# A change to a kernel

A Trainium2 kernel in Tile. Each change is traced through the code before it is run; then its result is given, and at the end why.

## The inputs

From the reference program:

~~~python
kernel_name = 'mk_gps_d4_gnn_r8_0fbc34'
~~~

The reference program's inputs, by name, type and shape:

~~~text
x: float32 [1250, 512]
src: int32 [20000]
dst: int32 [20000]
L0_gnn_W: float32 [512, 512]
L0_gnn_b: float32 [512]
L0_mix_ln1_g: float32 [2, 512]
L0_mix_ln1_b: float32 [2, 512]
L0_mix_ln2_g: float32 [2, 512]
L0_mix_ln2_b: float32 [2, 512]
L0_mix_Wq: float32 [2, 512, 512]
L0_mix_bq: float32 [2, 512]
L0_mix_Wk: float32 [2, 512, 512]
L0_mix_bk: float32 [2, 512]
L0_mix_Wv: float32 [2, 512, 512]
L0_mix_bv: float32 [2, 512]
L0_mix_Wo: float32 [2, 512, 512]
L0_mix_bo: float32 [2, 512]
L0_mix_proj: float32 [2, 256, 64]
L0_mix_W1: float32 [2, 512, 2048]
L0_mix_b1: float32 [2, 2048]
L0_mix_W2: float32 [2, 2048, 512]
L0_mix_b2: float32 [2, 512]
L0_ffn_gate_w: float32 [8, 512]
L0_ffn_w1: float32 [8, 512, 128]
L0_ffn_b1: float32 [8, 128]
L0_ffn_w2: float32 [8, 128, 512]
L0_ffn_b2: float32 [8, 512]
L0_ffn_sw1: float32 [512, 512]
L0_ffn_sb1: float32 [512]
L0_ffn_sw2: float32 [512, 512]
L0_ffn_sb2: float32 [512]
L1_gnn_W_l: float32 [512, 512]
L1_gnn_b_l: float32 [512]
L1_gnn_W_r: float32 [512, 512]
L1_gnn_gamma: float32 [512]
L1_gnn_beta: float32 [512]
L1_mix_norm_w: float32 [1, 1, 512]
L1_mix_w_qkv: float32 [512, 1536]
L1_mix_mem_kv: float32 [2, 8, 64, 8]
L1_mix_w_out: float32 [512, 512]
L1_mix_b_out: float32 [512]
L1_mix_out_norm_w: float32 [1, 1, 512]
L1_ffn_gw1: float32 [512, 256]
L1_ffn_gb1: float32 [256]
L1_ffn_gw2: float32 [256, 8]
L1_ffn_gb2: float32 [8]
L1_ffn_we1: float32 [8, 512, 1024]
L1_ffn_be1: float32 [8, 1024]
L1_ffn_we2: float32 [8, 1024, 512]
L1_ffn_be2: float32 [8, 512]
L2_gnn_W1: float32 [512, 512]
L2_gnn_b1: float32 [512]
L2_gnn_W2: float32 [512, 512]
L2_gnn_b2: float32 [512]
L2_mix_Wqkv: float32 [1536, 512]
L2_mix_Wout: float32 [512, 512]
L2_mix_bout: float32 [512]
L2_ffn_gate_w: float32 [512, 8]
L2_ffn_w1: float32 [8, 512, 256]
L2_ffn_w2: float32 [8, 256, 256]
L2_ffn_w3: float32 [8, 256, 512]
L2_ffn_n1: float32 [8, 256]
L2_ffn_n2: float32 [8, 256]
L3_gnn_W: float32 [512, 512]
L3_gnn_b: float32 [512]
L3_mix_W_v: float32 [512, 512]
L3_mix_W_theta: float32 [512, 512]
L3_ffn_gate_w: float32 [8, 512]
L3_ffn_w1: float32 [8, 512, 256]
L3_ffn_b1: float32 [8, 256]
L3_ffn_w2: float32 [8, 256, 512]
L3_ffn_b2: float32 [8, 512]
~~~

## The kernel

This version passes the check below. Parts that the changes do not touch are left out, as marked.

~~~python
from contextlib import ExitStack
import concourse.bass as bass
import concourse.tile as tile
from concourse import mybir
from concourse._compat import with_exitstack
from concourse.masks import make_identity
F32 = mybir.dt.float32
F16 = mybir.dt.float16
BF16 = mybir.dt.bfloat16
I32 = mybir.dt.int32
AF = mybir.ActivationFunctionType
OP = mybir.AluOpType
AX = mybir.AxisListType
T = 1250
D = 512
P = 128
NT, TP = 10, 125
NC = D // P
CH = [(0, 500), (500, 500), (1000, 250)]
H, C = 8, 64
E = 8
NB = 256
NE = 20000
EC = NE // TP
NMEM = 8
SL = 128
# ... lines 27 to 32 stand in the diff
    ("L0_ffn_b1", 8), ("L0_ffn_sb1", 4),
    ("L1_gnn_b_l", 4), ("L1_gnn_gamma", 4), ("L1_gnn_beta", 4),
    ("L1_mix_norm_w", 4), ("L1_ffn_gb1", 2), ("L1_ffn_be1", 64),
    ("L2_gnn_b1", 4), ("L2_ffn_n1", 16), ("L2_ffn_n2", 16), ("L3_ffn_b1", 16),
# ... lines 37 to 43 left out
def gps_d4_kernel(ctx: ExitStack, tc: tile.TileContext, a: dict, out: bass.AP):
# ... lines 45 to 49 left out
    wpool = ctx.enter_context(tc.tile_pool(name="wpool", bufs=3))
    dram = ctx.enter_context(tc.tile_pool(name="dram", bufs=1, space=bass.MemoryType.DRAM))
# ... lines 52 to 75 left out
    nc.gpsimd.iota(rev, pattern=[[0, NT], [-1, E]], base=E, channel_multiplier=0,
# ... lines 77 to 80 left out
    nc.gpsimd.affine_select(tri, onesh, pattern=[[1, TP]], base=-1, channel_multiplier=-1,
                            compare_op=OP.is_ge, fill=0.0)
    upto = const.tile([TP, E, E], F32, name="upto")
    nc.gpsimd.affine_select(upto, ones[:TP, :E * E].rearrange("p (a b) -> p a b", b=E),
                            pattern=[[1, E], [-1, E]], base=0, channel_multiplier=0,
                            compare_op=OP.is_ge, fill=0.0)
    def whole(name, shape, dt, pattern, base=0, mult=0):
        t = const.tile(shape, dt, name=name)
        nc.gpsimd.iota(t, pattern=pattern, base=base, channel_multiplier=mult,
# ... lines 90 to 93 left out
    for k in range(2):
        nc.gpsimd.iota(tokid[:, 0, k, :], pattern=[[1, NT]], base=0, channel_multiplier=0,
                       allow_small_or_imprecise_dtypes=True)
        nc.gpsimd.iota(tokid[:, 1, k, :], pattern=[[0, NT]], base=0, channel_multiplier=1,
                       allow_small_or_imprecise_dtypes=True)
    ks = const.tile([TP, 15], F32, name="ks")
    loadi = const.tile([1, NLOAD], F32, name="loadi")
    for o, pattern, base in ((ks[:, 0:10], [[SL, 10]], 0), (ks[:, 10:15], [[2 * SL, 5]], SL),
                             (loadi[:, :NPAIR], [[2, NPAIR]], 0),
                             (loadi[:, NPAIR:], [[1, NLOAD - NPAIR]], 2 * NPAIR)):
        nc.gpsimd.iota(o, pattern=pattern, base=base, channel_multiplier=0,
# ... lines 105 to 115 left out
    def bank():
        return psum.tile([P, 512], F32, tag="ps", name="ps")
# ... lines 118 to 132 left out
    def fea(c):
        return slice(c * P, (c + 1) * P)
    def mm(o, pairs):
        n = len(pairs)
        for i, (l, r) in enumerate(pairs):
            nc.tensor.matmul(o, l, r, start=(i == 0), stop=(i == n - 1))
    def transposed(src):
        ps = bank()
        for c in range(NC):
            nc.tensor.transpose(ps[:, tok(c)], src[:, fea(c)], ident[:TP, :TP])
        return ps[:, :NC * TP].rearrange("p (c t) -> p c t", t=TP)
    def ln_stats(src):
# ... lines 145 to 150 left out
        nc.scalar.activation(rstd, mv[:, :, 1], AF.Sqrt, bias=eps5[:TP])
# ... lines 152 to 156 left out
    def ln_one(o, src, t):
# ... lines 158 to 161 left out
        nc.scalar.activation(mv[:, 2:3], mv[:, 1:2], AF.Sqrt, bias=eps5[:TP])
# ... lines 163 to 186 left out
    def ln_rows(pool, rows, then):
        xT = trn(pool, "xnT")
        for t in range(NT):
# ... lines 190 to 193 left out
            nc.scalar.activation(mv[:, 2:3], mv[:, 1:2], AF.Sqrt, bias=eps5[:TP])
# ... lines 195 to 205 left out
        nc.vector.tensor_tensor(dst, ps, dst, op=OP.add)
# ... lines 207 to 210 left out
    def top2(sc):
        r = []
        for i in range(2):
# ... lines 214 to 218 left out
            first = S.small.tile([TP, NT], F32, tag="first", name="first")
            nc.vector.tensor_reduce(first, eq, AX.X, OP.max)
            oh = S.small.tile([TP, NT, E], F32, tag=f"oh{i}", name=f"oh{i}")
            nc.vector.tensor_tensor(oh, rev, bc(first, E), op=OP.is_equal)
# ... lines 223 to 228 left out
    def softmax8(lg):
        m = S.small.tile([TP, NT], F32, tag="sm", name="sm")
        nc.vector.tensor_reduce(m, lg, AX.X, OP.max)
        s = S.small.tile([TP, NT, E], F32, tag="sc", name="sc")
        nc.vector.tensor_tensor(s, lg, bc(m, E), op=OP.subtract)
# ... lines 234 to 236 left out
        nc.vector.tensor_tensor(s, s, bc(m, E), op=OP.mult)
        return s
    def combine(m1, oh1, m2, oh2, soft):
        w1 = S.small.tile([TP, NT], F32, tag="w1", name="w1")
        w2 = S.small.tile([TP, NT], F32, tag="w2", name="w2")
        if soft:
            nc.vector.tensor_tensor(w2, m2, m1, op=OP.subtract)
            nc.scalar.activation(w2, w2, AF.Exp)
            nc.vector.tensor_scalar(w1, w2, 1.0, None, op0=OP.add)
            nc.vector.reciprocal(w1, w1)
            nc.vector.tensor_tensor(w2, w2, w1, op=OP.mult)
        else:
# ... lines 249 to 252 left out
            nc.vector.tensor_tensor(w1, m1, s, op=OP.mult)
            nc.vector.tensor_tensor(w2, m2, s, op=OP.mult)
        comb = S.small.tile([TP, NT, E], F32, tag="comb", name="comb")
        nc.vector.tensor_tensor(comb, oh1, bc(w1, E), op=OP.mult)
        c2 = S.small.tile([TP, NT, E], F32, tag="c2", name="c2")
        nc.vector.tensor_tensor(c2, oh2, bc(w2, E), op=OP.mult)
        nc.vector.tensor_tensor(comb, comb, c2, op=OP.add)
        return comb, w1, w2
    def place(tmp, n_, oh1, oh2, w1, w2):
        def sm(name, shape, dt=F32):
            return (S.small if name in ("r_idx", "r_w", "r_exi") else tmp).tile(shape, dt, tag=name, name=name, bufs=1)
        v = nc.vector
        m = sm("r_m", [TP, NT + 1, E], BF16)
        v.tensor_tensor(m[:, :NT, :], oh1, oh2, op=OP.add)
        v.memset(m[:, NT, :], 0.0)
        ps = bank()
# ... lines 269 to 273 left out
        rank = sm("r_rank", [TP, NT + 1, E])
        v.tensor_copy(rank, ps[:TP, :w].rearrange("p (t e) -> p t e", e=E))
        le = sm("r_le", [TP, E, 15])
        v.tensor_tensor(le, ks[:, None, :].to_broadcast([TP, E, 15]), bc(rank[:, NT, :], 15), op=OP.is_lt)
        n = sm("r_n", [TP, 2, E])
# ... lines 279 to 281 left out
        pm = sm("r_pm", [TP, 2, E, E])
        for k in range(2):
            v.tensor_tensor(pm[:, k, :, :], upto, n[:, k:k + 1, :].to_broadcast([TP, E, E]), op=OP.mult)
        end = sm("r_end", [TP, 2, E])
        v.tensor_reduce(end, pm, AX.X, OP.add)
        base = sm("r_base", [TP, 1])
        v.tensor_scalar(base, end[:, 1, E - 1:E], 2.0, 2.0 * NPAIR, op0=OP.mult, op1=OP.max)
        th = sm("r_th", [1, 2, E])
        v.tensor_scalar(th[:, 0, :], end[:1, 0, :], base[:1, :], None, op0=OP.add)
        v.tensor_scalar(th[:, 1, :], end[:1, 1, :], 2.0, None, op0=OP.mult)
        le2 = sm("r_le2", [1, NLOAD, 2 * E])
        v.tensor_tensor(le2, bc(loadi, 2 * E), th.rearrange("p k e -> p (k e)")[:, None, :]
                        .to_broadcast([1, NLOAD, 2 * E]), op=OP.is_ge)
        ex = sm("r_ex", [1, NLOAD])
        v.tensor_reduce(ex, le2, AX.X, OP.add)
# ... lines 297 to 304 stand in the diff
        v.tensor_scalar(q[:, 1, :], n[:, 1, :], 2.0 * SL, None, op0=OP.mult)
        v.tensor_tensor(q[:, 2, :], end[:, 0, :], n[:, 0, :], op=OP.subtract)
        v.scalar_tensor_tensor(q[:, 2, :], end[:, 1, :], -2.0, q[:, 2, :], op0=OP.mult, op1=OP.add)
        v.tensor_scalar(q[:, 2, :], q[:, 2, :], base, float(SL), op0=OP.add, op1=OP.mult)
        def q_(k):
            return q[:, k:k + 1, :].to_broadcast([TP, NT, E])
        single = sm("r_single", [TP, NT, E])
        v.tensor_tensor(single, rank[:, :NT, :], q_(1), op=OP.is_ge)
        v.tensor_tensor(single, single, q_(2), op=OP.mult)
        slot = sm("r_slot", [TP, NT, E])
        v.tensor_tensor(slot, rank[:, :NT, :], q_(0), op=OP.add)
        v.tensor_tensor(slot, slot, single, op=OP.add)
        own = sm("r_own", [TP, 2, NT, E])
        v.tensor_tensor(own[:, 0], oh1, slot, op=OP.mult)
        v.tensor_tensor(own[:, 1], oh2, slot, op=OP.mult)
        slf = sm("r_slf", [TP, 2, NT])
# ... lines 321 to 323 left out
        ln = sm("r_ln", [TP, 2 * NT], I32)
        v.tensor_scalar(ln, sl, SL - 1, None, op0=OP.bitwise_and)
        ti = sm("r_ti", [TP, 2 * NT], I32)
        v.tensor_scalar(ti, sl, 7, None, op0=OP.logical_shift_right)
        lnh = sm("r_lnh", [TP, 2, 2 * NT], BF16)
        v.tensor_copy(lnh[:, 0, :], ln)
        v.tensor_copy(lnh[:, 1, :], ti)
        ohl = sm("r_ohl", [TP, 2 * NT, SL], BF16)
        v.tensor_tensor(ohl, bc(lnh[:, 0, :], SL), lanes[:, None, :].to_broadcast([TP, 2 * NT, SL]), op=OP.is_equal)
        oht = sm("r_oht", [TP, 3, 2 * NT, NTI], BF16)
        v.tensor_tensor(oht[:, 0], bc(lnh[:, 1, :], NTI), lanes[:, None, :NTI].to_broadcast([TP, 2 * NT, NTI]),
                        op=OP.is_equal)
        for k in range(2):
            v.tensor_tensor(oht[:, 1 + k], oht[:, 0], bc(tokid[:, k].rearrange("p k t -> p (k t)"), NTI), op=OP.mult)
        ps = bank()
        mm(ps[:, :2 * NTI].rearrange("p (k i) -> p k i", k=2), [(ohl[:, j, :], oht[:, 1:, j, :]) for j in range(2 * NT)])
        got = sm("r_got", [SL, 2, NTI])
        v.tensor_copy(got, ps[:, :2 * NTI].rearrange("p (k i) -> p k i", k=2))
        idf = sm("r_idf", [SL, NTI])
        v.scalar_tensor_tensor(idf, got[:, 0, :], float(TP), got[:, 1, :], op0=OP.mult, op1=OP.add)
        idx = sm("r_idx", [SL, NTI], I32)
        v.tensor_copy(idx, idf)
        def weights():
            rest = sm("r_rest", [TP, 2, NT])
            v.tensor_copy(rest[:, 0, :], w1)
            v.tensor_copy(rest[:, 1, :], w2)
            piece = sm("r_piece", [TP, 3, 2, NT], BF16)
# ... lines 351 to 354 left out
            ohw = sm("r_ohw", [TP, 3, 2 * NT, NTI], BF16)
            for k in range(3):
                v.tensor_tensor(ohw[:, k], oht[:, 0], bc(piece[:, k].rearrange("p k t -> p (k t)"), NTI), op=OP.mult)
            ps = bank()
            mm(ps[:, :3 * NTI].rearrange("p (k i) -> p k i", k=3),
               [(ohl[:, j, :], ohw[:, :, j, :]) for j in range(2 * NT)])
            w = sm("r_w", [SL, NTI])
# ... lines 362 to 375 stand in the diff
            w = self.weights(e, len(self.got))
            xg = []
            for t in tiles:
                g = self.pool.tile([SL, D], F32, tag="xg", name="xg", bufs=self.bufs)
                nc.gpsimd.indirect_dma_start(g, None, self.rows,
                                             bass.IndirectOffsetOnAxis(ap=self.idx[:, t:t + 1], axis=0))
                xg.append(g)
            self.got.append((tiles, w, xg))
# ... lines 384 to 393 stand in the diff
            ps = bank()
            for c in range(NC):
# ... lines 396 to 408 stand in the diff
                                         bass.IndirectOffsetOnAxis(ap=slots[n][:, k * NT + t:k * NT + t + 1], axis=0))
            nc.vector.tensor_tensor(x[:, t, :], x[:, t, :], y, op=OP.add)
    def gate_logits(xT, gw, kc=NC):
        ps = bank()
# ... lines 413 to 420 left out
        def tile(self, xT, t):
            mm(self.ps[:TP, t * E:(t + 1) * E], [(xT[:, c, tok(t)], self.gw[:, c, :]) for c in range(self.kc)])
# ... lines 423 to 445 left out
    def ffn_unit(pool, xT, w1, w2, act, b1, finish):
        for c0, cn in CH:
            hT = pool.tile([P, NC, 500], F32, tag="hT", name="hT", bufs=2)
            for f in range(NC):
                ps = bank()
                mm(ps[:, :cn], [(w1[:, c, fea(f)], xT[:, c, c0:c0 + cn]) for c in range(NC)])
                nc.scalar.activation(hT[:, f, :cn], ps[:, :cn], act, bias=b1(f))
            for t, o in tiles_of(c0, cn):
                finish(t, hT, slice(o, o + TP), w2)
    def plain_finish(dst):
        def f(t, hT, at, w2):
            ps = bank()
            mm(ps[:TP, :], [(hT[:, k, at], w2[:, k, :]) for k in range(NC)])
# ... lines 459 to 468 left out
    adj = dram.tile([T * T + P, 1], F32, name="adj")
    class Graph:
        def __init__(self, pool, first, x):
            self.pool = pool
            self.next = 0
            nc.vector.tensor_scalar(first, x[:, 7:, :].rearrange("p t d -> p (t d)")[:, :T], 3e38, 0.0,
                                    op0=OP.is_gt, op1=OP.is_lt)
# ... lines 476 to 481 stand in the diff
            pool = self.pool
            with tc.tile_pool(name="edges", bufs=1) as ep:
                half = EC // 2
                ei = ep.tile([half, 2, 2, TP], I32, name="ei")
                for k, n in enumerate(("src", "dst")):
                    nc.sync.dma_start(ei[:, k, :, :], a[n].rearrange("(p c e) -> p c e", c=2, e=TP))
                kf = ep.tile([half, 2, TP], F32, name="kf")
                nc.vector.tensor_scalar(kf, ei[:, 0], float(T), None, op0=OP.mult)
                nc.vector.tensor_tensor(kf, kf, ei[:, 1], op=OP.add)
                self.keys = dram.tile([EC, TP], F32, name="keys")
                nc.sync.dma_start(self.keys.rearrange("(p c) e -> p (c e)", c=2), kf.rearrange("p c e -> p (c e)"))
                self.key = pool.tile([TP, EC], F32, name="key")
                ps = bank()
                for c in range(2):
                    nc.tensor.transpose(ps[:TP, c * half:(c + 1) * half], kf[:, c, :], ident[:half, :half])
                nc.vector.tensor_copy(self.key.rearrange("p (h c) -> p c h", c=2),
                                      ps[:TP, :EC].rearrange("p (c h) -> p c h", c=2))
            self.waste = pool.tile([TP, 1], F32, name="waste")
            nc.gpsimd.iota(self.waste, pattern=[[0, 1]], base=T * T, channel_multiplier=1,
                           allow_small_or_imprecise_dtypes=True)
            self.off = pool.tile([TP, EC], F32, name="off")
            nc.vector.tensor_scalar(self.off, self.key, self.waste, None, op0=OP.subtract)
            self.mask = pool.tile([TP, TP], F32, name="mask")
            nc.gpsimd.affine_select(self.mask, ones[:TP, :TP], pattern=[[1, TP]], base=0,
                                    channel_multiplier=-1, compare_op=OP.is_ge, fill=128.0)
            no = self.pool.tile([TP, TP], F32, name="no")
            nc.vector.tensor_scalar(no, z[:, :TP], 3e38, 0.0, op0=OP.is_gt, op1=OP.is_lt)
            nc.vector.tensor_tensor(self.mask, self.mask, no, op=OP.add)
        def add(self):
# ... lines 511 to 525 left out
            m = pool.tile([TP, EG], F32, tag="first", name="first", bufs=2)
# ... lines 527 to 555 left out
    def inv_sqrt_deg(deg):
        r = S.small.tile([TP, NT], F32, tag="dis", name="dis")
        nc.scalar.activation(r, deg, AF.Sqrt, bias=ones[:TP, 0:1])
# ... lines 559 to 561 left out
        ps = bank()
        mm(ps[:TP, :], [(AT[:, s, tok(d)], src[:, s, :]) for s in range(NT)])
        return ps[:TP, :]
    def gained(xT, t, ps, gb):
        g, b, k = gb
        for c in range(NC):
            if c % 2:
                nc.scalar.activation(xT[:, c, tok(t)], ps[:, c, :], AF.Identity, bias=col(b, k + c), scale=col(g, k + c))
# ... lines 570 to 572 left out
    def l0_front(pool, x0, xn, hs):
# ... lines 574 to 577 left out
        before = None
        for t in range(NT + 1):
            if t < NT:
                mv = ln_one(xn[:, t, :], x0, t)
                r = S.small.tile([TP, 2], F32, tag="r2", name="r2", bufs=4)
                nc.vector.tensor_tensor(r[:, 0:1], mv[:, 2:3], mv[:, 2:3], op=OP.mult)
                nc.scalar.activation(r[:, 1:2], mv[:, 1:2], AF.Sqrt, bias=eps5[:TP], scale=r[:, 0:1])
# ... lines 585 to 598 left out
    def l0_gnn(hs, xn):
# ... lines 600 to 602 left out
        for t in range(NT):
# ... lines 604 to 606 left out
            nc.scalar.activation(u, u, AF.Relu, scale=dis[:, t:t + 1])
# ... lines 608 to 611 left out
    def l0_attention(pool, i, xm, yT=None, aside=lambda: None):
# ... lines 613 to 619 left out
        def proj_T(w, c, c0, cn, o, b):
            ps = bank()
            mm(ps[:, :cn], [(w[:, k, fea(c)], yT[:, k, c0:c0 + cn]) for k in range(NC)])
            nc.vector.tensor_scalar(o, ps[:, :cn], col(b, 4 * i + c), NORM, op0=OP.add, op1=OP.mult)
        with tc.tile_pool(name=f"kv{i}", bufs=1) as kp:
# ... lines 625 to 655 left out
            def dashes(kT, low, t0):
                ex = kp.tile([TP, 2, 2, NB], F32, tag="ex", name="ex", bufs=7)
                ps = [bank() for _ in range(2)]
# ... lines 659 to 662 left out
                for j in range(2):
                    nc.vector.tensor_reduce(low[:, j, t0:t0 + 2], ps[j][:TP, :].rearrange("p (u m) -> p u m", u=2),
                                            AX.X, OP.max, negate=True)
                    for u in range(2):
                        nc.scalar.activation(ex[:, j, u, :], ps[j][:TP, u * NB:(u + 1) * NB], AF.Exp,
                                             bias=low[:, j, t0 + u:t0 + u + 1])
                return ex
            def weighted(c, low, half):
# ... lines 671 to 684 left out
                for j in range(2):
                    nc.scalar.activation(f[:, j, :], f[:, j, :], AF.Exp, bias=ng[:, j:j + 1], scale=-1.0)
# ... lines 687 to 690 left out
            class Context:
                def __init__(self, c, vw, ex):
                    self.c, self.vw, self.ex = c, vw, ex
                    self.ps = [bank() for _ in range(2)]
                def step(self, k):
                    for u in range(2):
                        t = 2 * k + u
                        for j in range(2):
                            nc.tensor.matmul(self.ps[j][:C + 1, :NB], self.vw[j][:, t, :], self.ex[k][:, j, u, :],
                                             start=(t == 0), stop=(t == NT - 1))
                def end(self):
# ... lines 702 to 715 left out
            for c in range(NC):
                low = S.small.tile([TP, 2, NT], F32, tag="low", name="low")
                ex = []
                for k in range(NT // 2):
                    ex.append(dashes(kT, low, 2 * k))
# ... lines 721 to 734 left out
        with tc.tile_pool(name=f"q{i}", bufs=1) as qp:
# ... lines 736 to 799 left out
    def l0_mlp(pool, i, xm):
        yT = ln_T(pool, xm, ("L0_mix_ln2_g", "L0_mix_ln2_b", 4 * i))
        add_row(xm, row_bc(a["L0_mix_b2"][i]), nc.vector)
        with tc.tile_pool(name=f"mlp{i}", bufs=1) as mp:
            for u in range(4):
                w1 = load_w(a["L0_mix_W1"][i][:, u * D:(u + 1) * D])
                w2 = load_w(a["L0_mix_W2"][i][u * D:(u + 1) * D, :])
                ffn_unit(mp, yT, w1, w2, AF.Gelu, lambda f: col("L0_mix_b1", 16 * i + 4 * u + f),
                         plain_finish(xm))
    def layer0_mixers():
# ... lines 810 to 812 left out
        with tc.tile_pool(name="l0a", bufs=1) as pool:
            xn = nat(pool, "xn")
            hs = nat(pool, "hs")
            with tc.tile_pool(name="l0n", bufs=1) as lp:
# ... lines 817 to 838 left out
    def layer0_ffn():
        with tc.tile_pool(name="l0b", bufs=1) as pool:
# ... lines 841 to 850 left out
            comb, _, _ = combine(*top2(softmax8(lg)), soft=False)
            add_row(x, row_bc(a["L0_ffn_sb2"]))
            add_expert_bias(comb, a["L0_ffn_b2"])
            for g in range(2):
                w1 = wpool.tile([P, NC, D], F32, tag="w", name="w")
                for e in range(4):
                    nc.sync.dma_start(w1[:, :, fea(e)], a["L0_ffn_w1"][4 * g + e].rearrange("(c p) f -> p c f", p=P))
                w2 = load_w(a["L0_ffn_w2"][4 * g:4 * g + 4].rearrange("e f h -> (e f) h"))
                def finish(t, hT, at, w2):
                    for e in range(4):
                        ps = bank()
                        mm(ps[:TP, :], [(hT[:, e, at], w2[:, e, :])])
                        add_scaled(ps, comb, 4 * g + e, t)
                ffn_unit(pool, xT, w1, w2, AF.Relu, lambda f: col("L0_ffn_b1", 4 * g + f), finish)
            ffn_unit(pool, xT, load_w(a["L0_ffn_sw1"]), load_w(a["L0_ffn_sw2"]), AF.Relu,
                     lambda f: col("L0_ffn_sb1", f), plain_finish(x))
    class LinearAttention:
        def __init__(self, pool, xT, scale, rs=None, mem=None):
            self.xT, self.scale, self.rs, self.mem = xT, scale, rs, mem
            self.mix = pool.tile([P, NC, D], F32, tag="mix", name="mix")
        def q_start(self, pool, t, wq):
# ... lines 872 to 880 left out
            else:
                nc.scalar.activation(q, q, AF.Exp, scale=self.rs[:, t:t + 1])
# ... lines 883 to 892 left out
        def out(self, pool, wq, use):
            before = None
            for t in range(NT + 1):
                q = self.q_start(pool, t, wq) if t < NT else None
                if before is not None:
                    use(t - 1, self.q_end(pool, before))
# ... lines 899 to 906 left out
        def v_mem(self):
# ... lines 908 to 910 left out
            for c in range(NC):
                nc.tensor.transpose(ps[:NMEM, fea(c)], mvT[:, c, :], ident)
            self.mv = S.small.tile([NMEM, D], F32, tag="mvn", name="mvn", bufs=1)
            nc.scalar.copy(self.mv, ps[:NMEM, :])
        def k_start(self, kp, c, wk, row):
            nk = T if self.mem is None else T + NMEM
            kT = kp.tile([P, T + NMEM], F32, tag="kT", name="kT", bufs=2)
            for c0, cn in CH:
                ps = bank()
                mm(ps[:, :cn], [(wk[:, k, fea(c)], self.xT[:, k, c0:c0 + cn]) for k in range(NC)])
# ... lines 921 to 928 left out
            nc.scalar.activation(kT[:, :nk], kT[:, :nk], AF.Exp, bias=m[:, 0:1], accum_out=m[:, 1:2])
            nc.vector.reciprocal(m[:, 1:2], m[:, 1:2])
            if self.scale != 1.0:
                nc.vector.tensor_scalar(m[:, 1:2], m[:, 1:2], self.scale, None, op0=OP.mult)
            return kT, m
        def k_end(self, kp, c, kT, m, v, wo):
            kn = kp.tile([TP, NT, P], F32, tag="kn", name="kn", bufs=1)
            for t0 in range(0, NT, 4):
                k = min(4, NT - t0)
                ps = bank()
                for j in range(k):
                    nc.tensor.transpose(ps[:TP, fea(j)], kT[:, tok(t0 + j)], ident)
                copy(kn[:, t0:t0 + k, :], ps[:TP, :k * P].rearrange("p (t d) -> p t d", d=P))
            pairs = [(v[:, t, fea(c)], kn[:, t, :]) for t in range(NT)]
            if self.mem is not None:
# ... lines 944 to 947 left out
                pairs.append((self.mv[:, fea(c)], km))
# ... lines 949 to 958 left out
        def keys(self, kp, wk, row, v, wo):
            last = None
            for c in range(NC):
                k = self.k_start(kp, c, wk, row)
                if c:
                    self.k_end(kp, c - 1, *last, v, wo)
                last = k
            self.k_end(kp, NC - 1, *last, v, wo)
    SQD = 512.0 ** 0.5
    def layer1_mixers():
        scales = dram.tile([T, 1], F32, name="scales")
        with tc.tile_pool(name="l1x", bufs=1) as pool:
# ... lines 971 to 984 left out
            for t in range(NT):
                mv = ln_one(xn[:, t, :], x, t)
                n = S.small.tile([TP, 1], F32, tag="norm", name="norm", bufs=3)
                nc.scalar.activation(n, mv[:, 1:2], AF.Sqrt, scale=float(D))
# ... lines 989 to 996 left out
            with tc.tile_pool(name="l1k", bufs=1) as kp:
# ... lines 998 to 1003 left out
            for f in range(NC):
                for c0, cn in CH:
                    ps = bank()
                    mm(ps[:, :cn], [(xn[:, s, fea(f)], AT[:, s, c0:c0 + cn]) for s in range(NT)])
                    nc.vector.tensor_tensor(mT[:, f, c0:c0 + cn], ps[:, :cn], inv_in[:, c0:c0 + cn], op=OP.mult)
            hT = pool.tile([P, NC, T], F32, tag="n1", name="hT")
            for f in range(NC):
                st = S.small.tile([P, 5, 6], F32, tag="bst", name="bst")
                for c0, cn in CH:
                    ps = bank()
                    mm(ps[:, :cn], [(wr[:, c, fea(f)], xnT[:, c, c0:c0 + cn]) for c in range(NC)]
                       + [(wl[:, c, fea(f)], mT[:, c, c0:c0 + cn]) for c in range(NC)])
                    nc.scalar.activation(hT[:, f, c0:c0 + cn], ps[:, :cn], AF.Identity, bias=col("L1_gnn_b_l", f))
                    for k in range(c0 // 250, (c0 + cn) // 250):
                        nc.vector.bn_stats(st[:, k, :], hT[:, f, k * 250:(k + 1) * 250])
# ... lines 1019 to 1021 left out
                nc.scalar.activation(g[:, 0:1], mv[:, 1:2], AF.Sqrt, bias=eps5)
# ... lines 1023 to 1026 left out
                nc.scalar.activation(hT[:, f, :], hT[:, f, :], AF.Relu, bias=g[:, 1:2], scale=g[:, 0:1])
# ... lines 1028 to 1030 left out
            def turned_back(t):
                ps = bank()
                for c in range(NC):
                    nc.tensor.transpose(ps[:TP, fea(c)], hT[:, c, tok(t)], ident)
                add_to(x[:, t, :], ps[:TP, :])
            def use(t, rows):
                y = op.tile([TP, D], F32, tag="y", name="y", bufs=3)
                nc.vector.tensor_tensor(y, rows, b[:TP, :], op=OP.add)
                z = S.small.tile([TP, D], F32, tag="z", name="z")
                n = S.small.tile([TP, 1], F32, tag="norm", name="norm", bufs=3)
                nc.scalar.activation(z, y, AF.Square, accum_out=n)
                nc.scalar.activation(n, n, AF.Sqrt)
                nc.vector.tensor_scalar(n, n, 1e-12, None, op0=OP.max)
                nc.vector.reciprocal(n, n)
                nc.vector.scalar_tensor_tensor(y, y, n, ow[:TP, :], op0=OP.mult, op1=OP.mult)
                nc.gpsimd.tensor_tensor(x[:, t, :], x[:, t, :], y, op=OP.add)
                turned_back(t)
            with tc.tile_pool(name="l1o", bufs=1) as op:
                att.out(op, wq, use)
    def layer1_ffn():
        KH = 8
        rows = dram.tile([T, D], F32, name="rows1")
        with tc.tile_pool(name="l1o", bufs=1) as op:
            c0 = COL["L1_ffn_be1"]
            late = []
            def weights(e, n):
# ... lines 1057 to 1061 left out
                b1 = op.tile([P, KH], F32, tag="b1", name="b1", bufs=3)
                nc.sync.dma_start(b1, a["cols"][:, bass.ds(e * KH + c0, KH)])
# ... lines 1064 to 1066 left out
                return w[0:2], b1, w[2:4]
            with tc.tile_pool(name="l1b", bufs=1) as pool:
# ... lines 1069 to 1072 left out
                def then(xT, t):
                    for q0, cn in CH:
                        if q0 + cn != (t + 1) * TP:
                            continue
                        for f in range(2):
                            ps = bank()
                            mm(ps[:, :cn], [(w[:, c, fea(f)], xT[:, c, q0:q0 + cn]) for c in range(NC)])
                            nc.scalar.activation(gT[:, f, q0:q0 + cn], ps[:, :cn], AF.Relu, bias=col("L1_ffn_gb1", f))
                        for t, _ in tiles_of(q0, cn):
# ... lines 1082 to 1087 left out
                idx, exi, slot_weights = place(pool, 0, oh1, oh2, cw1, cw2)
                experts = Experts(op, rows, idx, exi, weights, ahead=1, bufs=5)
                experts.start()
                wsl = slot_weights()
# ... lines 1092 to 1109 stand in the diff
            xnT = trn(pool, "xnT")
            wv, wk = (load_w(a["L2_mix_Wqkv"][:, k * D:(k + 1) * D]) for k in (2, 1))
            wo = load_w(a["L2_mix_Wout"])
# ... lines 1113 to 1119 stand in the diff
            row = S.small.tile([P, D], F32, tag="bias", name="bias", bufs=1)
            r1, r2 = row_bc(a["L2_mix_bout"]), row_bc(a["L2_gnn_b2"])
            nc.gpsimd.tensor_tensor(row, r1, r2, op=OP.add)
            add_row(x, row)
            wq = load_w(a["L2_mix_Wqkv"][:, :D])
            w1, w2 = load_w(a["L2_gnn_W1"]), load_w(a["L2_gnn_W2"])
            with tc.tile_pool(name="l2k", bufs=1) as kp:
                att.keys(kp, wk, None, v, wo)
            with tc.tile_pool(name="l2o", bufs=1) as op:
                att.out(op, wq, lambda t, rows: add_to(x[:, t, :], rows))
            sT = pool.tile([P, NC, T], F32, tag="n2", name="sT")
            for f in range(NC):
                for c0, cn in CH:
                    ps = bank()
                    mm(ps[:, :cn], [(xn[:, s, fea(f)], AT[:, s, c0:c0 + cn]) for s in range(NT)])
                    nc.vector.tensor_tensor(sT[:, f, c0:c0 + cn], ps[:, :cn], xnT[:, f, c0:c0 + cn], op=OP.add)
            with tc.tile_pool(name="l2g", bufs=1) as gp:
                ffn_unit(gp, sT, w1, w2, AF.Relu, lambda f: col("L2_gnn_b1", f), plain_finish(x))
    def rsqrt(pool, v, tag):
# ... lines 1139 to 1141 left out
        nc.vector.tensor_scalar(h.bitcast(I32), v.bitcast(I32), 1, None, op0=OP.logical_shift_right)
        nc.vector.tensor_scalar(r.bitcast(I32), h.bitcast(I32), -1.0, float(0x5f3759df), op0=OP.mult, op1=OP.add)
        for _ in range(3):
            nc.vector.tensor_tensor(h, r, r, op=OP.mult)
            nc.vector.tensor_tensor(h, h, v, op=OP.mult)
            nc.vector.tensor_scalar(h, h, -0.5, 1.5, op0=OP.mult, op1=OP.add)
            nc.vector.tensor_tensor(r, r, h, op=OP.mult)
# ... lines 1149 to 1156 stand in the diff
                n = op.tile([P, 2], F32, tag=tag, name=tag, bufs=4)
                nc.sync.dma_start(n, a["cols"][:, bass.ds(e * 2 + COL[name], 2)])
                return n
            class Half:
# ... lines 1161 to 1168 left out
            def weights1(e, n):
                w1 = half1().rearrange("p (c n) -> p c n", c=NC)
                nc.sync.dma_start(w1, a["L2_ffn_w1"][bass.ds(e, 1), :, :].rearrange("o (c p) h -> p (o c) h", p=P))
                return w1
            with tc.tile_pool(name="l2b", bufs=1) as pool:
# ... lines 1174 to 1177 left out
                idx, exi, slot_weights = place(pool, 1, oh1, oh2, cw1, cw2)
                experts = Experts(op, rows, idx, exi, weights1)
                experts.start()
                wsl = slot_weights()
            with tc.tile_pool(name="l2e", bufs=1) as pool:
                def expert(i):
                    return nc.sync.value_load(exi[0:1, i:i + 1], min_val=0, max_val=E - 1)
                def square(h, ss):
                    z = pool.tile([SL, DH], F32, tag="z", name="z", bufs=2)
                    nc.scalar.activation(z, h, AF.Square, accum_out=ss)
                def turned(h, r, o, n):
                    ps = bank()
                    for j in range(n):
                        nc.vector.tensor_scalar(h[:, o + j, :], h[:, o + j, :], r[:, o + j:o + j + 1], None, op0=OP.mult)
                        for k in range(2):
                            nc.tensor.transpose(ps[:, (k * n + j) * SL:(k * n + j + 1) * SL], h[:, o + j, fea(k)], ident)
                    return ps[:, :2 * n * SL].rearrange("p (k s) -> p k s", k=2)
                class Group:
                    def __init__(self, loads):
                        self.loads = loads
                    def means(self, ss, tag):
                        nc.vector.tensor_scalar(ss, ss, 1.0 / DH, 1e-6, op0=OP.mult, op1=OP.add)
                        return rsqrt(pool, ss, tag)
                    def first(self, source):
                        self.h1 = pool.tile([SL, GT, DH], F32, tag="h1", name="h1", bufs=2)
                        ss = pool.tile([SL, GT], F32, tag="s1", name="s1", bufs=2)
                        self.at, o = [], 0
                        for _ in self.loads:
                            tiles, w1, xg = next(source)
                            n = len(tiles)
                            xgT = by_feature(pool, xg)
                            ps = bank()
                            for j in range(n):
                                mm(ps[:, j * DH:(j + 1) * DH], [(xgT[:, c, j * SL:(j + 1) * SL], w1[:, c, :]) for c in range(NC)])
                            nc.scalar.activation(self.h1[:, o:o + n, :], ps[:, :n * DH].rearrange("p (j d) -> p j d", d=DH),
                                                 AF.Gelu)
                            for j in range(o, o + n):
                                square(self.h1[:, j, :], ss[:, j:j + 1])
                            self.at.append((o, tiles))
                            o += n
                        self.r1 = self.means(ss, "r1")
                    def second(self):
                        self.h1T = pool.tile([P, 2, GT * SL], F32, tag="h1T", name="h1T", bufs=2)
                        self.h2 = pool.tile([SL, GT, DH], F32, tag="h2", name="h2", bufs=2)
                        ss = pool.tile([SL, GT], F32, tag="s2", name="s2", bufs=2)
                        for i, (o, tiles) in zip(self.loads, self.at):
                            n = len(tiles)
                            e = expert(i)
                            w2 = op.tile([P, 2, DH], F32, tag="w2", name="w2", bufs=4)
                            nc.sync.dma_start(w2, a["L2_ffn_w2"][bass.ds(e, 1), :, :].rearrange("o (c p) h -> p (o c) h", p=P))
                            n1 = cols_of(e, "L2_ffn_n1", "n1")
                            pt = turned(self.h1, self.r1, o, n)
                            for k in range(2):
                                nc.vector.tensor_scalar(self.h1T[:, k, o * SL:(o + n) * SL], pt[:, k, :], n1[:, k:k + 1], None,
                                                        op0=OP.mult)
                            ps = bank()
                            for j in range(n):
                                mm(ps[:, j * DH:(j + 1) * DH],
                                   [(self.h1T[:, k, (o + j) * SL:(o + j + 1) * SL], w2[:, k, :]) for k in range(2)])
                            nc.scalar.activation(self.h2[:, o:o + n, :], ps[:, :n * DH].rearrange("p (j d) -> p j d", d=DH),
                                                 AF.Gelu)
                            for j in range(o, o + n):
                                square(self.h2[:, j, :], ss[:, j:j + 1])
                        self.r2 = self.means(ss, "r2")
                    def third(self):
                        for i, (o, tiles) in zip(self.loads, self.at):
                            n = len(tiles)
                            e = expert(i)
                            w3 = half3().rearrange("p (c n) -> p c n", c=2)
                            nc.sync.dma_start(w3, a["L2_ffn_w3"][bass.ds(e, 1), :, :].rearrange("o (c p) h -> p (o c) h", p=P))
                            n2 = cols_of(e, "L2_ffn_n2", "n2")
                            pt = turned(self.h2, self.r2, o, n)
                            sT = pool.tile([P, 2, 2 * SL], F32, tag="sT", name="sT", bufs=3)
                            for k in range(2):
                                nc.vector.scalar_tensor_tensor(sT[:, k, :n * SL], pt[:, k, :], n2[:, k:k + 1],
                                                               self.h1T[:, k, o * SL:(o + n) * SL], op0=OP.mult, op1=OP.add)
# ... lines 1254 to 1271 stand in the diff
            dis = inv_sqrt_deg(degI)
            w = load_w(a["L3_gnn_W"])
            wv = load_w(a["L3_mix_W_v"])
            wt = load_w(a["L3_mix_W_theta"])
# ... lines 1276 to 1282 stand in the diff
                    nc.tensor.matmul(sums[c][:, c * P:], xn[:, t, fea(c)], xn[:, t, c * P:],
                                     start=(t == 0), stop=(t == NT - 1))
                ps = bank()
# ... lines 1286 to 1290 left out
            for c in range(1, NC):
                ps = bank()
                for k in range(c):
                    nc.tensor.transpose(ps[:, fea(k)], gram[:, k, fea(c)], ident)
# ... lines 1295 to 1305 left out
            for c in range(NC):
                ps = bank()
                mm(ps, [(gram[:, k, fea(c)], wv[:, k, :]) for k in range(NC)])
# ... lines 1309 to 1319 left out
            for c in range(NC):
                ps = bank()
                mm(ps, [(wt[:, k, fea(c)], half[:, k, :]) for k in range(NC)])
# ... lines 1323 to 1329 left out
    def layer3_ffn():
        DF = 256
        rows = dram.tile([T, D], F32, name="rows3")
        with tc.tile_pool(name="l3o", bufs=1) as op:
            def weights(e, n):
                w = wpool.tile([P, NC, D], F32, tag="w", name="w").rearrange("p c n -> p (c n)")
                w1 = w[:, :NC * DF].rearrange("p (c n) -> p c n", c=NC)
                w2 = w[:, NC * DF:].rearrange("p (c n) -> p c n", c=2)
                b1 = op.tile([P, 2], F32, tag="b1", name="b1", bufs=3)
                nc.sync.dma_start(w1, a["L3_ffn_w1"][bass.ds(e, 1), :, :].rearrange("o (c p) f -> p (o c) f", p=P))
                nc.sync.dma_start(b1, a["cols"][:, bass.ds(e * 2 + COL["L3_ffn_b1"], 2)])
                nc.sync.dma_start(w2, a["L3_ffn_w2"][bass.ds(e, 1), :, :].rearrange("o (k p) d -> p (o k) d", p=P))
                return w1, b1, w2
            with tc.tile_pool(name="l3b", bufs=1) as pool:
# ... lines 1344 to 1347 left out
                idx, exi, slot_weights = place(pool, 2, oh1, oh2, cw1, cw2)
                experts = Experts(op, rows, idx, exi, weights)
                experts.start()
# ... lines 1351 to 1371 stand in the diff
        with tc.tile_pool(name="small", bufs=2) as S.small:
            stage()
_TURNED = ["L0_gnn_W", "L0_ffn_gate_w", "L1_gnn_W_l", "L1_gnn_W_r", "L2_mix_Wqkv", "L2_mix_Wout",
           "L3_mix_W_v", "L3_mix_W_theta", "L3_ffn_gate_w"]
def _layout(inputs):
    import numpy as np
    given = {k: np.asarray(v) for k, v in inputs.items()}
    packed = {n for n, _ in COLS}
    arrays = {k: np.ascontiguousarray(v.T if k in _TURNED else v) for k, v in given.items() if k not in packed}
    arrays["L0_mix_proj"] = np.ascontiguousarray(given["L0_mix_proj"].transpose(0, 2, 1))
    arrays["cols"] = np.ascontiguousarray(
        np.concatenate([given[n].reshape(-1, P) for n, _ in COLS], axis=0).T)
# ... lines 1384 to 1400 left out
~~~

## The check

Each version is built for the chip and then run in the instruction-level simulator with its race detector on. The run must end, and the outputs must be finite and agree with the reference within bounds. A version can fail by a data race, a semaphore race, a deadlock, NaN or inf, wrong values, a read of memory that it has not written, or a refusal by the build. The simulator fills memory that was never written with NaN and refuses most reads of bytes that still belong to an earlier tile. Tile gives a tile its slot at its first write; tiles of one tag take their slots in the order in which the code first writes them, while other ready work may be reordered; a deadlock over slots is found when the kernel is built. The race detector takes semaphore waits and drains, with what follows from them, as order. Queue order serves between TensorE's matmuls and transposes, except in the row-tile case below; on another engine it does not order a compute instruction's write after an earlier compute instruction's read, whatever the distance. It also counts as data races, when nothing orders them, two engines on one PSUM bank and 32-partition quadrant, reads included; two matmuls from different row tiles of one tiling mode into one bank and quadrant; and two Pool instructions in which different Q7 cores both read or both write the same 16 partitions, the cores being counted from each operand's start partition. A wait on an engine's compute instruction covers its earlier compute instructions. Most reads of SBUF or PSUM bytes last written under another tensor's name are refused, padding included.

## Change 1, to the kernel above

~~~diff
--- before.py
+++ after.py
@@ -27,6 +27,7 @@
 NTI = 27
 NPAIR = 9
 NLOAD = 18
+RARE = 3
 COLS = [
     ("L0_mix_ln1_g", 8), ("L0_mix_ln1_b", 8), ("L0_mix_ln2_g", 8), ("L0_mix_ln2_b", 8),
     ("L0_mix_bq", 8), ("L0_mix_bk", 8), ("L0_mix_b1", 32),
@@ -297,8 +298,9 @@
         ge = sm("r_ge", [1, NLOAD])
         v.tensor_scalar(ge, loadi, base[:1, :], -float(E), op0=OP.is_ge, op1=OP.mult)
         v.tensor_tensor(ex, ex, ge, op=OP.add)
-        exi = sm("r_exi", [1, NLOAD], I32)
-        v.tensor_scalar(exi, ex, float(E - 1), None, op0=OP.min)
+        exi = sm("r_exi", [1, NLOAD + 1], I32)
+        v.tensor_scalar(exi[:, :NLOAD], ex, float(E - 1), None, op0=OP.min)
+        v.tensor_scalar(exi[:, NLOAD:], end[:1, 0, E - 1:E], base[:1, :], None, op0=OP.add)
         q = sm("r_q", [TP, 3, E])
         v.tensor_tensor(q[:, 0, :], end[:, 1, :], n[:, 1, :], op=OP.subtract)
         v.tensor_scalar(q[:, 0, :], q[:, 0, :], 2.0 * SL, None, op0=OP.mult)
@@ -362,14 +364,17 @@
             v.tensor_reduce(w, ps[:, :3 * NTI].rearrange("p (k i) -> p i k", k=3), AX.X, OP.add)
             return w
         return idx, exi, weights
-    LOADS = [l for k in range(NPAIR) for l in ((k, (2 * k, 2 * k + 1)), (NPAIR + k, (2 * NPAIR + k,)))]
+    LOADS = ([l for k in range(NPAIR) for l in ((k, (2 * k, 2 * k + 1)), (NPAIR + k, (2 * NPAIR + k,)))
+              if l[0] < NLOAD - RARE] + [(k, (NPAIR + k,)) for k in range(NLOAD - RARE, NLOAD)])
+    OFTEN = NLOAD - RARE
     class Experts:
         def __init__(self, pool, rows, idx, exi, weights, ahead=2, bufs=6):
             self.pool, self.rows, self.idx, self.exi = pool, rows, idx, exi
             self.weights, self.ahead, self.bufs = weights, ahead, bufs
             self.got = []
+            self.most = OFTEN
         def fetch(self):
-            if len(self.got) == NLOAD:
+            if len(self.got) == self.most:
                 return
             i, tiles = LOADS[len(self.got)]
             e = nc.sync.value_load(self.exi[0:1, i:i + 1], min_val=0, max_val=E - 1)
@@ -384,10 +389,17 @@
         def start(self):
             for _ in range(self.ahead):
                 self.fetch()
-        def __iter__(self):
-            for n in range(NLOAD):
+        def each(self, first, last):
+            for n in range(first, last):
                 self.fetch()
                 yield self.got[n]
+        def run(self, use):
+            use(range(OFTEN), self.each(0, OFTEN))
+            used = nc.values_load(self.exi[0:1, NLOAD:NLOAD + 1], min_val=2 * NPAIR, max_val=NTI)
+            with tc.If(used > NTI - RARE):
+                self.most = NLOAD
+                self.start()
+                use(range(OFTEN, NLOAD), self.each(OFTEN, NLOAD))
     def by_feature(pool, xg):
         xgT = pool.tile([P, NC, 2 * SL], F32, tag="xgT", name="xgT", bufs=2)
         for j, g in enumerate(xg):
@@ -396,13 +408,13 @@
                 nc.tensor.transpose(ps[:, fea(c)], g[:, fea(c)], ident)
             nc.vector.tensor_copy(xgT[:, :, j * SL:(j + 1) * SL], ps.rearrange("p (c s) -> p c s", c=NC))
         return xgT
-    def put(pool, ps, i, yd, scale):
+    def put(pool, ps, i, scale):
         y = pool.tile([SL, D], F32, tag="y", name="y", bufs=3)
         nc.scalar.mul(y, ps, scale)
         nc.scalar.dma_start(yd[i * SL:(i + 1) * SL, :], y)
-    yds = [dram.tile([NTI * SL, D], F32, name=f"yd{n}") for n in range(3)]
+    yd = dram.tile([NTI * SL, D], F32, name="yd")
     slots = [const.tile([TP, 2 * NT], I32, name=f"slots{n}") for n in range(3)]
-    def arrive(pool, n, yd, t):
+    def arrive(pool, n, t):
         for k in range(2):
             y = pool.tile([TP, D], F32, tag=f"came{k}", name=f"came{k}", bufs=2)
             nc.gpsimd.indirect_dma_start(y, None, yd,
@@ -476,6 +488,10 @@
             for t in range(NT):
                 move(nc.gpsimd, adj[t * TP * T:(t + 1) * TP * T, :].rearrange("(p d) o -> p (d o)", d=T), first)
             nc.gpsimd.dma_start(adj[T * T:T * T + TP, :], first[:, 0:1])
+            n = RARE * SL // 4
+            for k in range(4):
+                r = (NTI - RARE) * SL + k * n
+                nc.gpsimd.dma_start(yd[r:r + n, :], first[:n, :D])
             self.count = pool.tile([TP, EC], F32, name="count")
             self.cell = pool.tile([TP, EC], I32, name="cell")
         def start(self, z):
@@ -1092,18 +1108,20 @@
                 add_expert_bias(comb, a["L1_ffn_be2"], pool)
             with tc.tile_pool(name="l1e", bufs=1) as pool:
                 late.append(pool)
-                for tiles, (w1, b1, w2), xg in experts:
-                    xgT = by_feature(pool, xg)
-                    ns = len(tiles) * SL
-                    hT = [pool.tile([P, NC, 2 * SL], F32, tag=f"hT{u}", name=f"hT{u}", bufs=2) for u in range(2)]
-                    for f in range(KH):
-                        ps = bank()
-                        mm(ps[:, :ns], [(w1[f // NC][:, c, fea(f % NC)], xgT[:, c, :ns]) for c in range(NC)])
-                        nc.scalar.activation(hT[f // NC][:, f % NC, :ns], ps[:, :ns], AF.Gelu, bias=b1[:, f:f + 1])
-                    for j, t in enumerate(tiles):
-                        ps = bank()
-                        mm(ps, [(hT[k // NC][:, k % NC, j * SL:(j + 1) * SL], w2[k // NC][:, k % NC, :]) for k in range(KH)])
-                        put(pool, ps, t, yds[0], wsl[:, t:t + 1])
+                def use(_, loads):
+                    for tiles, (w1, b1, w2), xg in loads:
+                        xgT = by_feature(pool, xg)
+                        ns = len(tiles) * SL
+                        hT = [pool.tile([P, NC, 2 * SL], F32, tag=f"hT{u}", name=f"hT{u}", bufs=2) for u in range(2)]
+                        for f in range(KH):
+                            ps = bank()
+                            mm(ps[:, :ns], [(w1[f // NC][:, c, fea(f % NC)], xgT[:, c, :ns]) for c in range(NC)])
+                            nc.scalar.activation(hT[f // NC][:, f % NC, :ns], ps[:, :ns], AF.Gelu, bias=b1[:, f:f + 1])
+                        for j, t in enumerate(tiles):
+                            ps = bank()
+                            mm(ps, [(hT[k // NC][:, k % NC, j * SL:(j + 1) * SL], w2[k // NC][:, k % NC, :]) for k in range(KH)])
+                            put(pool, ps, t, wsl[:, t:t + 1])
+                experts.run(use)
     def layer2_mixers():
         with tc.tile_pool(name="l2x", bufs=1) as pool:
             xn = nat(pool, "n1")
@@ -1113,7 +1131,7 @@
             att = LinearAttention(pool, xnT, 1.0)
             v = nat(pool, "n2")
             for t in range(NT):
-                arrive(pool, 0, yds[0], t)
+                arrive(pool, 0, t)
                 ln_one(xn[:, t, :], x, t)
                 nc.scalar.copy(xnT[:, :, tok(t)], transposed(xn[:, t, :]))
                 att.v_tile(v, t, wv)
@@ -1149,8 +1167,7 @@
         return r
     def layer2_ffn():
         DH = 256
-        GL = 6
-        GT = 3 * GL // 2
+        GT = 9
         rows = dram.tile([T, D], F32, name="rows2")
         with tc.tile_pool(name="l2o", bufs=1) as op:
             def cols_of(e, name, tag):
@@ -1254,18 +1271,20 @@
                             for j, t in enumerate(tiles):
                                 ps = bank()
                                 mm(ps, [(sT[:, k, j * SL:(j + 1) * SL], w3[:, k, :]) for k in range(2)])
-                                put(pool, ps, t, yds[1], wsl[:, t:t + 1])
-                source = iter(experts)
-                g = [Group([LOADS[n][0] for n in range(k, k + GL)]) for k in range(0, NLOAD, GL)]
-                g[0].first(source)
-                g[1].first(source)
-                g[0].second()
-                g[2].first(source)
-                g[1].second()
-                g[0].third()
-                g[2].second()
-                g[1].third()
-                g[2].third()
+                                put(pool, ps, t, wsl[:, t:t + 1])
+                def use(loads, source):
+                    n = len(loads) // 3
+                    g = [Group([LOADS[k][0] for k in loads[i * n:(i + 1) * n]]) for i in range(3)]
+                    g[0].first(source)
+                    g[1].first(source)
+                    g[0].second()
+                    g[2].first(source)
+                    g[1].second()
+                    g[0].third()
+                    g[2].second()
+                    g[1].third()
+                    g[2].third()
+                experts.run(use)
     def layer3_mixers():
         with tc.tile_pool(name="l3a", bufs=1) as pool:
             xn, xnT, hs = nat(pool, "xn"), trn(pool, "xnT"), nat(pool, "hs")
@@ -1276,7 +1295,7 @@
             b = row_bc(a["L3_gnn_b"])
             sums = [bank() for _ in range(NC)]
             for t in range(NT):
-                arrive(pool, 1, yds[1], t)
+                arrive(pool, 1, t)
                 ln_one(xn[:, t, :], x, t)
                 nc.scalar.copy(xnT[:, :, tok(t)], transposed(xn[:, t, :]))
                 for c in range(NC):
@@ -1351,21 +1370,23 @@
                 wsl = slot_weights()
                 add_expert_bias(comb, a["L3_ffn_b2"], pool)
             with tc.tile_pool(name="l3e", bufs=1) as pool:
-                for tiles, (w1, b1, w2), xg in experts:
-                    xgT = by_feature(pool, xg)
-                    ns = len(tiles) * SL
-                    hT = pool.tile([P, 2, 2 * SL], F32, tag="hT", name="hT", bufs=3)
-                    for f in range(2):
-                        ps = bank()
-                        mm(ps[:, :ns], [(w1[:, c, fea(f)], xgT[:, c, :ns]) for c in range(NC)])
-                        nc.scalar.activation(hT[:, f, :ns], ps[:, :ns], AF.Gelu_apprx_tanh, bias=b1[:, f:f + 1])
-                    for j, t in enumerate(tiles):
-                        ps = bank()
-                        mm(ps, [(hT[:, k, j * SL:(j + 1) * SL], w2[:, k, :]) for k in range(2)])
-                        put(pool, ps, t, yds[2], wsl[:, t:t + 1])
+                def use(_, loads):
+                    for tiles, (w1, b1, w2), xg in loads:
+                        xgT = by_feature(pool, xg)
+                        ns = len(tiles) * SL
+                        hT = pool.tile([P, 2, 2 * SL], F32, tag="hT", name="hT", bufs=3)
+                        for f in range(2):
+                            ps = bank()
+                            mm(ps[:, :ns], [(w1[:, c, fea(f)], xgT[:, c, :ns]) for c in range(NC)])
+                            nc.scalar.activation(hT[:, f, :ns], ps[:, :ns], AF.Gelu_apprx_tanh, bias=b1[:, f:f + 1])
+                        for j, t in enumerate(tiles):
+                            ps = bank()
+                            mm(ps, [(hT[:, k, j * SL:(j + 1) * SL], w2[:, k, :]) for k in range(2)])
+                            put(pool, ps, t, wsl[:, t:t + 1])
+                experts.run(use)
             with tc.tile_pool(name="take", bufs=1) as pool:
                 for t in range(NT):
-                    arrive(pool, 2, yds[2], t)
+                    arrive(pool, 2, t)
                     move(nc.sync, out[tok(t), :], x[:, t, :])
     for stage in (layer0_mixers, layer0_ffn, layer1_mixers, layer1_ffn,
                   layer2_mixers, layer2_ffn, layer3_mixers, layer3_ffn):
~~~

### Trace

1. The hunks, in order.
- `RARE = 3` is a new constant.
- `exi` grows from [1, 18] to [1, 19] I32. The new column 18 is `end[:1, 0, E-1:E]` plus `base[:1]`.
- `LOADS` is reordered, `OFTEN` = 15 is added, and `Experts` gets `most`, `each` and `run`. `run` holds a `values_load` and a `tc.If`.
- `put` and `arrive` lose their `yd` argument. Three DRAM tiles `yds` become one `yd` of [27*128, 512].
- `Graph` adds four gpsimd DMAs from `first` into `yd`.
- The layer 1 and layer 3 expert loops move into `use(_, loads)`.
- Layer 2 drops `GL`, sets `GT = 9`, and forms three groups of `len(loads) // 3` loads.

2. `LOADS` by hand. The filtered part keeps `l[0] < 15`.
- k=0 gives (0,(0,1)) and (9,(18,)). k=1 gives (1,(2,3)) and (10,(19,)). k=5 gives (5,(10,11)) and (14,(23,)).
- For k=6, 7, 8 the single has l[0] = 15, 16, 17 and is dropped, so only the pairs (6,(12,13)), (7,(14,15)) and (8,(16,17)) stay.
- That makes 9 pairs and 6 singles, 15 loads. The tail is (15,(24,)), (16,(25,)), (17,(26,)), since `NPAIR + k` = 24, 25, 26.
- All 27 tiles appear once, each with its old `exi` column. `OFTEN` = 15 agrees.

3. Is the condition right? `base` is max(2 * pairs, 18), and `end[:, 0, E-1]` is the count of single tiles. Column 18 is therefore one past the last used tile, from 18 up to 27. `used > 24` is true exactly when tile 24 or later holds tokens. Both operands start at partition 0, and the write to I32 matches how the other columns are written. Bytes 0..17 are written by the first line and byte column 18 by the second, before any load. This closes.

4. Fetch order. `start` runs `ahead` = 2 fetches, and `each(0, 15)` fetches once per trip, before yielding `self.got[n]`.
- Trip n=0: `got` goes from 2 to 3. Trip n=12: 14 to 15. Trips 13 and 14 return at once because `len(self.got) == self.most`.
- In the If, `most` = 18 and `start` fetches 15 and 16. Trip n=15 fetches 17, and n=16 and 17 return.
- With `ahead=1` in layer 1: `start` fetches 15, n=15 fetches 16, n=16 fetches 17.
No index leaves the list.

5. Who writes rows 24*128 to 27*128 of `yd` when the If is skipped? The added DMAs have n = 3*128//4 = 96 rows each, at r = 3072, 3168, 3264, 3360, ending at 3456 = 27*128. The source is `first[:96, :512]`. `first` is (x > 3e38) < 0, so zeros, and it is T wide with TP rows, as `first[:, 0:1]` to TP rows shows. All 384 rows are covered under the name `yd`. Rows 0..3071 come from `put` in the 15 unconditional loads: tiles 0..17 and 18..23, which is 24 tiles. Nothing unwritten is left for the gathers.

6. Does one `yd` for three layers race? Layer 2's `put` overwrites rows that layer 1's `arrive` gathered in `layer2_mixers`. The tile is a pool tile, and every semaphore for write-after-read comes from tracked accesses. The price is order, not correctness. This closes.

7. Layer 2 groups. Before, 6 loads were 3 pairs and 3 singles, 9 tiles in every group, which equals GT. Now n = 15 // 3 = 5.
- Group 0: loads 0, 9, 1, 10, 2, with 2+1+2+1+2 = 8 tiles.
- Group 1: loads 11, 3, 12, 4, 13, with 1+2+1+2+1 = 7 tiles.
- Group 2: loads 5, 14, 6, 7, 8, with 2+1+2+2+2 = 9 tiles.
- Rare groups: one load, one tile each.
The maximum is 9, so `h1`, `h2` and `h1T` are wide enough.

8. Is anything read across the full GT width? In `first`, `ss = pool.tile([SL, GT], F32, tag="s1", ...)`. It is written only by `square(self.h1[:, j, :], ss[:, j:j + 1])` for j in `range(o, o + n)`. In group 0 this writes columns 0..7. Column 8 gets no write: no memset stands in `first`, and its body is printed whole.

Then `self.r1 = self.means(ss, "r1")`, and `means` runs `nc.vector.tensor_scalar(ss, ss, 1.0 / DH, 1e-6, ...)` over all of `ss`, 9 columns. Column 8, 4 bytes on each of 128 partitions, is read in group 0's first trip through layer 2. `rsqrt` goes over the same width.

9. Could those bytes have been written under this name? Group 0 makes a new `s1` tile in pool `l2e`, and no `square` writes its column 8. The space is either never written, hence NaN, or was used by earlier pools, in which case the bytes still belong to another tile. Both are a bad read. `second` repeats it for `s2`, and group 1 leaves columns 7 and 8. In groups 0 and 1 the later uses `r[:, o + j:o + j + 1]` stay below 8, so the outputs would not take the value, but the read itself takes place on every schedule, outside the If.

10. The remaining places. In layers 1 and 3, `use` slices `xgT[:, c, :ns]` and `hT[..., :ns]` with `ns = len(tiles) * SL`, so single loads never read the unwritten half. Layer 2's `h1T` and `h2` are sliced by `o` and `n` too. `turned` slices `ps[:, :2 * n * SL]`, all of it written. Only `ss` is taken whole. The slots needed inside the If depend on pool rotation, and the `weights` bodies of layer 1 are partly left out; no printed line shows a cycle.

11. Weighing. The reordered loads, the `used` count and the zeroed `yd` rows hold up. The `ss` read in `means` is certain: 8 of 9 columns are written in group 0 of `layer2_ffn`, and all 9 are read. The forecast is a refused read of unwritten or foreign bytes; a NaN report is the nearest alternative, with a build failure over the If less supported.

Verdict before the run: it reads memory that it has not written, or goes out of bounds (chance of passing: 6 in 100).

### Result

The version read memory that it had not written, or went out of bounds.

~~~text
RuntimeError: Attempt to read data for sbuf tensor s1_12846 (id: 1379) accessed memory that's potentially conflicting with
  - xnT_12435 (line 131, id: 1300)
~~~

## Trying a fix

Step 8 found this fault, and step 9 its second form: `s1_12846` is the `ss` tile of `first`, read by `means` over columns that no `square` wrote, whose bytes still belong to `xnT_12435`. `s2` in `second` carries the same slip. Filling both tiles leaves every shape unchanged.

~~~diff
--- before.py
+++ after.py
@@ -1219,4 +1219,5 @@
                         self.h1 = pool.tile([SL, GT, DH], F32, tag="h1", name="h1", bufs=2)
                         ss = pool.tile([SL, GT], F32, tag="s1", name="s1", bufs=2)
+                        nc.vector.memset(ss, 1.0)
                         self.at, o = [], 0
                         for _ in self.loads:
@@ -1238,4 +1239,5 @@
                         self.h2 = pool.tile([SL, GT, DH], F32, tag="h2", name="h2", bufs=2)
                         ss = pool.tile([SL, GT], F32, tag="s2", name="s2", bufs=2)
+                        nc.vector.memset(ss, 1.0)
                         for i, (o, tiles) in zip(self.loads, self.at):
                             n = len(tiles)
~~~

All nine columns are now written before `means` reads them, also in the one-tile groups inside the If. Tile orders the fill before each `accum_out`, which replaces its column; unused columns stay finite and are never picked up. No space is added. The risk left is a fault that the stop hid: halves of weight tiles carried into the `tc.If`, in partly unprinted code. That is the main doubt against a likely pass. Chance of passing: 77 in 100.

The patched version passed the check.

The pass confirms that with the fills the read in `means` no longer meets unwritten or foreign bytes, wherever the run reached it. The build accepted the `tc.If`, but no printed line shows whether the run entered it, so the pass does not rule out a fault that shows only when its body runs. The patched version was not run on a chip. It cures the fault and gives up no part of the change, but each `square` now waits for a fill. The `s2` fill was not tested alone, so its need rests on the code.

## Why change 1 failed

The deciding rule comes from the check: most reads of bytes that still belong to an earlier tile are refused, the one in `means` among them, whether or not a result uses them. Before the change each group held three pairs and three singles, so every column was written.

On a chip the stray column would only be scaled and put through `rsqrt`, and `r[:, o + j:o + j + 1]` never takes it, so results would stand (not run).

The trace in hindsight. Steps 8 and 9 decided it and hold. Step 3 is false in its unit: "Bytes 0..17" and "byte column 18" are I32 elements 0..17 and element 18, while its condition `used > 24` stands. By the code, the one-tile groups inside the If repeat the read with eight columns unwritten.

Step 6 rested on Tile's tracking of the DRAM tile, and step 10 left slot rotation inside the If open with `weights` partly unprinted. The pass bears out step 6 for the accesses that the run made. A deadlock over slots would have been found at the build, which both versions got through; what happens when the body of the If runs stays open, since the run is not shown to have entered it. Step 11's doubt about a build refusal over the If was already settled by the failing run, which got past the build to the read.

To carry over. When a change makes group sizes uneven while a tile keeps the width of the largest group, check every operation that takes the whole tile against the columns that the smallest group writes.
